# A change to a kernel

A Trainium2 kernel in raw Bass. Each change is traced through the code before it is run; then its result is given, and at the end why.

## The inputs

From the reference program:

~~~python
kernel_name = 'mk_lm_tower_d2_tok_ids512_r4_344c06'
~~~

The reference program's inputs, by name, type and shape:

~~~text
x: int32 [32, 256]
L0_tok_emb_table: float32 [8001, 128]
L0_tok_pos_emb: float32 [1024, 128]
L0_tok_conv_w: float32 [4, 128, 1, 7]
L0_tok_conv_b: float32 [4, 128]
L0_tok_ln_g: float32 [4, 128]
L0_tok_ln_b: float32 [4, 128]
L0_tok_w1: float32 [4, 128, 256]
L0_tok_b1: float32 [4, 256]
L0_tok_grn_w: float32 [4, 256]
L0_tok_grn_b: float32 [4, 256]
L0_tok_w2: float32 [4, 256, 128]
L0_tok_b2: float32 [4, 128]
L0_attn_ln_w: float32 [128]
L0_attn_ln_b: float32 [128]
L0_attn_W_in: float32 [128, 128]
L0_attn_conv_w: float32 [64, 64, 5]
L0_attn_conv_b: float32 [64]
L0_attn_nu_log: float32 [64]
L0_attn_theta_log: float32 [64]
L0_attn_gamma_log: float32 [64]
L0_attn_B_re: float32 [64, 64]
L0_attn_B_im: float32 [64, 64]
L0_attn_C_re: float32 [64, 64]
L0_attn_C_im: float32 [64, 64]
L0_attn_W_out: float32 [128, 64]
L0_attn_b_out: float32 [128]
L0_ffn_gate_w: float32 [128, 16]
L0_ffn_w1: float32 [16, 128, 512]
L0_ffn_b1: float32 [16, 512]
L0_ffn_w2: float32 [16, 512, 128]
L0_ffn_b2: float32 [16, 128]
L0_ffn_sw1: float32 [128, 512]
L0_ffn_sb1: float32 [512]
L0_ffn_sw2: float32 [512, 128]
L0_ffn_sb2: float32 [128]
L1_attn_w_qkv: float32 [128, 384]
L1_attn_b_qkv: float32 [384]
L1_attn_w_dconv: float32 [8, 1, 9, 1]
L1_attn_w_proj: float32 [128, 128]
L1_attn_b_proj: float32 [128]
L1_ffn_Wr: float32 [128, 8]
L1_ffn_br: float32 [8]
L1_ffn_W1: float32 [8, 128, 512]
L1_ffn_b1: float32 [8, 512]
L1_ffn_W2: float32 [8, 512, 128]
L1_ffn_b2: float32 [8, 128]
~~~

## The kernel

This version passes the check below. Parts that the changes do not touch are left out, as marked.

~~~python
from contextlib import ExitStack
import concourse.bass as bass
from concourse import mybir
F32 = mybir.dt.float32
BF16 = mybir.dt.bfloat16
I32 = mybir.dt.int32
ALU = mybir.AluOpType
ACT = mybir.ActivationFunctionType
AX = mybir.AxisListType.X
P = 128
C = 128
T = 8192
SEQ = 256
UNIT = 1024
NU = T // UNIT
UB = UNIT // SEQ
UT = UNIT // P
NT = T // P
L = 4
# ... lines 20 to 32 left out
    def sb(self, name, shape, dt=F32):
        return self.ctx.enter_context(self.nc.sbuf_tensor(f"{self.tag}_{name}", shape, dt))
    def pb(self, name, shape, dt=F32):
        return self.ctx.enter_context(self.nc.psum_tensor(f"{self.tag}_{name}", shape, dt))
    def sem(self, name):
        self.sems.append(self.nc.alloc_semaphore(f"{self.tag}_{name}"))
        return self.sems[-1]
# ... lines 40 to 43 left out
def bc(ap, at, n):
    pat = [list(x) for x in ap.ap]
    pat.insert(at, [0, n])
    return bass.AP(tensor=ap.tensor, offset=ap.offset, ap=pat)
def wait_alone(eng, sem, value, tick):
    eng.wait_ge(sem, value)
    eng.sem_inc(tick, 1)
# ... lines 51 to 73 left out
        rows = s.sb("rows", [P, 2, UT, C])
        posr = s.sb("posr", [P, 2, C])
        posT = s.sb("posT", [P, SEQ])
        ps = s.pb("ps", [P, 2, UNIT])
        ps_pos = s.pb("pspos", [P, SEQ])
        ps_ids = s.pb("psids", [P, NT])
        s_in, s_idf, s_tr, s_idx = s.sem("in"), s.sem("idf"), s.sem("tr"), s.sem("idx")
        s_rows, s_free, s_hT, s_ps = s.sem2("rows"), s.sem2("free"), s.sem2("hT"), s.sem2("ps")
# ... lines 82 to 136 left out
        lg = s.sb("lg", [P, L])
# ... lines 138 to 141 left out
        s_in, s_g, s_mm = s.sem("in"), s.sem("g"), s.sem("mm")
        block = s.block()
        NIN = 10
# ... lines 145 to 183 left out
def convnext_blocks(nc, k, w, hT, table, ybuf2):
    NALL = L * NU
    LAG = 3
    NP = NU // 2
    with Stage(nc, "cnx") as s:
# ... lines 189 to 207 left out
        S = {n: s.sem(n) for n in ("mid", "conv", "cent", "sq", "stat", "stc", "rs", "inv", "norm", "w1", "gelu", "ss", "g",
                                   "gm", "sc", "w2s", "w2", "out", "wl")}
        s_tick = s.sem("tick")
# ... lines 211 to 216 left out
        def seqs(ap):
            return ap.rearrange("p (b t) -> p b t", t=SEQ)
# ... lines 219 to 229 left out
        def one(ap, i):
            return ap[:, i:i + 1] if isinstance(i, int) else ap[:, bass.ds(i, 1)]
# ... lines 232 to 250 left out
        def _(dve):
            def taps(i, some):
                src, dst = seqs(i.unit()), seqs(y[:, i.v, :])
# ... lines 254 to 261 left out
            def step(j, u):
                this, norm, last = Item(j, u, 0), Item(j, u, 1), Item(j, u, 3)
                if last.there:
                    v = last.v
                    dve.wait_ge(S["gm"], last.n + 1)
                    dve.tensor_scalar(gm[:, v, :], ps_gm, 1e-6, None, ALU.add)
                    dve.drain()
                    dve.reciprocal(gm[:, v, :], gm[:, v, :])
                    dve.drain()
                    dve.tensor_tensor(gs[:, v, :, :], g[:, v, :, :], bc(gm[:, v, :], 1, 2), ALU.mult)
                    dve.drain()
                    for h in range(2):
                        scaled = dve.tensor_scalar(gs[:, v, h, :], gs[:, v, h, :], w["gw"][:, last.l, h:h + 1], 1.0,
                                                   ALU.mult, ALU.add)
                    scaled.then_inc(S["sc"], 1)
                if this.there:
                    dve.wait_ge(S["mid"], this.n + 1)
                    taps(this, [t for t in range(KC) if t != mid]).then_inc(S["conv"], 1)
                if norm.there:
                    dve.wait_ge(S["inv"], norm.n + 1)
                    dve.tensor_tensor(yn[:, norm.v, :], y[:, norm.v, :], ps_inv[:, :], ALU.mult)\
                        .then_inc(S["norm"], 1)
            steps(dve, step)
        @block.scalar
        def _(act):
            def middle(i):
                act.activation(y[:, i.v, :], i.unit(), ACT.Identity, bias=one(w["cb"], i.l),
                               scale=w["cw"][:, i.l, mid:mid + 1]).then_inc(S["mid"], 1)
# ... lines 290 to 295 left out
            def step(j, u):
                this, after, wide, small = Item(j, u, 0), Item(j, u, -1), Item(j, u, 1), Item(j, u, 2)
                if after.there:
                    if wide.there:
                        wait_alone(act, S["norm"], wide.n + 1, s_tick)
                    middle(after)
                if this.there:
                    act.wait_ge(S["cent"], this.n + 1)
                    act.activation(ysq[:, this.v, :], ps_c[:, :], ACT.Square).then_inc(S["sq"], 1)
                if wide.there:
                    wait_alone(act, S["w1"], wide.n * 2 + 1, s_tick)
                    act.activation(gl[:, wide.v, 0, :], ps_wide[:, :], ACT.Gelu, bias=w["b1"][:, wide.l, 0:1])\
                        .then_inc(S["gelu"], 1)
                if this.there:
                    act.wait_ge(S["stat"], this.n + 1)
                    act.activation(st[:, this.v, :], ps_c[:, 0:UT], ACT.Copy)\
                        .then_inc(S["stc"], 1)
                if wide.there:
                    act.drain()
                    squares(wide, 0)
                    wait_alone(act, S["w1"], wide.n * 2 + 2, s_tick)
                    act.activation(gl[:, wide.v, 1, :], ps_wide[:, :], ACT.Gelu, bias=w["b1"][:, wide.l, 1:2])\
                        .then_inc(S["gelu"], 1)
                    act.drain()
                    squares(wide, 1).then_inc(S["ss"], 1)
                if small.there:
                    wait_alone(act, S["w2"], small.n + 1, s_tick)
                    act.activation(out[:, small.v, :], ps_out[:, :], ACT.Identity, bias=one(w["b2"], small.l))\
                        .then_inc(S["out"], 1)
            steps(act, step)
        @block.gpsimd
        def _(pool):
# ... lines 328 to 331 left out
            def step(j, u):
                i = Item(j, u, 2)
                if i.there:
                    wait_alone(pool, S["sc"], i.n + 1, s_tick)
                    for h in range(2):
                        last = pool.tensor_tensor(w2s[:, i.v, h, :, :], bc(w["w2"][:, i.l, h, :], 1, UB),
                                                  bc(gs[:, i.v, h, :], 2, C), ALU.mult)
                    last.then_inc(S["w2s"], 1)
                i = Item(j, u, 0)
                if i.there:
                    wait_alone(pool, S["stc"], i.n + 1, s_tick)
                    pool.tensor_scalar(rs[:, i.v, :], st[:, i.v, :], 1e-6, None, ALU.add)
                    pool.drain()
                    pool.tensor_tensor(rs[:, i.v, :], rs[:, i.v, :], k["nhalf"][:, 0:UT], ALU.pow)\
                        .then_inc(S["rs"], 1)
                    if u == 0:
                        if not isinstance(j, int) or j > 0:
                            wait_alone(pool, S["w1"], i.n * 2, s_tick)
                        pool.tensor_copy(w1c[:, :], w["w1"][:, i.l, :]).then_inc(S["wl"], 1)
                i = Item(j, u, 1)
                if i.there:
                    pool.wait_ge(S["ss"], i.n + 1)
                    pool.tensor_tensor(g[:, i.v, :, :], ss[:, i.v, :, :],
                                       k["half"][:, 0:2 * UB].rearrange("p (a b) -> p a b", a=2), ALU.pow)\
                        .then_inc(S["g"], 1)
                i = Item(j, u, 2)
                if i.there:
                    wait_alone(pool, S["out"], i.n + 1, s_tick)
                    pool.tensor_tensor(i.unit(), i.unit(), out[:, i.v, :], ALU.add)
            steps(pool, step)
        @block.tensor
        def _(pe):
# ... lines 364 to 374 left out
            def step(j, u):
                this, wide, small = Item(j, u, 0), Item(j, u, 1), Item(j, u, 2)
                if this.there:
                    pe.wait_ge(S["conv"], this.n + 1)
                    for c in range(2):
                        last = pe.matmul(ps_c[:, c * 512:(c + 1) * 512], k["cent"][:, :],
                                         y[:, this.v, c * 512:(c + 1) * 512], start=True, stop=True)
                    last.then_inc(S["cent"], 1)
                if wide.there:
                    if u == 1:
                        pe.wait_ge(S["wl"], j + 1)
                    pe.wait_ge(S["norm"], wide.n + 1)
                    if small.there:
                        pe.wait_ge(S["gelu"], wide.n * 2)
                    widen(wide, 0)
                if this.there:
                    pe.wait_ge(S["sq"], this.n + 1)
                    for t in range(UT):
                        last = pe.matmul(ps_c[:, t:t + 1], ysq[:, this.v, t * P:(t + 1) * P], k["mean"][:, 0:1],
                                         start=True, stop=True)
                    last.then_inc(S["stat"], 1)
                if wide.there:
                    pe.wait_ge(S["gelu"], wide.n * 2 + 1)
                    widen(wide, 1)
                if small.there:
                    pe.wait_ge(S["w2s"], small.n + 1)
                    narrow(small)
                if this.there:
                    pe.wait_ge(S["rs"], this.n + 1)
                    for t in range(UT):
                        last = pe.matmul(ps_inv[:, t * P:(t + 1) * P], bc(rs[:, this.v, t:t + 1], 1, P)[:, :, 0],
                                         k["ident"][:, :], start=True, stop=True)
                    last.then_inc(S["inv"], 1)
                if wide.there:
                    pe.wait_ge(S["g"], wide.n + 1)
                    if small.there:
                        pe.wait_ge(S["out"], small.n + 1)
                    for h in range(2):
                        last = pe.matmul(ps_gm, k["half_mean"][:, :], g[:, wide.v, h, :], start=(h == 0), stop=(h == 1))
                    last.then_inc(S["gm"], 1)
            steps(pe, step)
S_ = 64
# ... lines 417 to 420 left out
PI = 3.14159265358979
ROUND = 12582912.0
def lru_weights(nc, k, w, d):
    with Stage(nc, "lwt") as s:
# ... lines 425 to 437 left out
        bn = s.sb("bn", [P, S_])
# ... lines 439 to 444 left out
        ps = s.pb("ps", [P, 8, 512])
        s_in, s_ex, s_lm, s_q, s_sin = s.sem("in"), s.sem("ex"), s.sem("lm"), s.sem("q"), s.sem("sin")
        s_bn, s_cc, s_t, s_bnT, s_m, s_cwt, s_wit = (s.sem(n) for n in ("bn", "cc", "t", "bnT", "m", "cwt", "wit"))
        block = s.block()
        NIN = 21
# ... lines 450 to 532 left out
                dve.tensor_copy(w["bc"][:, n, :], ps[:, 4, n * P:(n + 1) * P])
# ... lines 534 to 556 left out
def lru_block(nc, k, w, hT, x2T, lg, xrows, ybuf):
    NP = NU // 2
    W = SEQ + 4
    with Stage(nc, "lru") as s:
# ... lines 561 to 576 left out
        bs = s.sb("bs", [P, 2, UT, 6])
        ba = s.sb("ba", [P, 2, UT, 2])
        rb = s.sb("rb", [P, 2, UT])
        x2 = tb
        x2c = s.sb("x2c", [P, 2, UNIT])
        ps = s.pb("ps", [P, 2, 4, 512])
        names = ("hx", "sq", "T1", "htk", "rs", "x1", "z", "hx1", "Tz", "zT", "win", "V2", "gx", "A", "t", "u", "scan",
                 "q", "p", "y", "o", "wo", "h1", "bn", "rb", "x2", "T2", "x2T", "x2c", "lg", "lgc", "st", "sx", "sy")
        S = {n: s.sem2(n) for n in names}
        s_pad, s_tick = s.sem("pad"), s.sem("tick")
        block = s.block()
        flat = lambda ap: ap.rearrange("p a b -> p (a b)")
        seqs = lambda ap: ap.rearrange("p (b t) -> p b t", t=SEQ)
        def bank(u, n, rows=slice(0, P)):
            return ps[rows, u, n:n + 2, :].rearrange("p a b -> p (a b)")
        @block.sync
        def _(sp):
            with sp.Fori(0, NP) as j:
                for u in range(2):
                    rows = lambda t: t[bass.ds(j * 2 * UNIT + u * UNIT, UNIT), :].rearrange("(t p) c -> p t c", p=P)
# ... lines 597 to 605 left out
        def _(act):
            with act.Fori(0, NP) as j:
# ... lines 608 to 621 left out
                for u in range(2):
# ... lines 623 to 625 left out
                    act.activation(V2[0:S_, u, :, 2:2 + SEQ], seqs(bank(u, 2, slice(0, S_))), ACT.Identity,
                                   bias=w["bin"][0:S_, 0:1])
                    act.activation(V2[S_:P, u, :, 1:1 + SEQ], seqs(bank(u, 2, slice(0, S_))), ACT.Identity,
                                   bias=w["bin"][0:S_, 0:1]).then_inc(S["V2"][u], 1)
                    act.activation(gx[:, u, :], bank(u, 2, slice(S_, P)), ACT.Gelu,
                                   bias=w["bin"][S_:P, 0:1]).then_inc(S["gx"][u], 1)
# ... lines 632 to 637 left out
        def _(pool):
# ... lines 639 to 642 left out
            nh = k["nhalf"][:, 0:UT]
            with pool.Fori(0, NP) as j:
                for u in range(2):
                    mean, sq = st[:, u, 0:UT], st[:, u, UT:2 * UT]
# ... lines 647 to 681 left out
                    pool.tensor_tensor(rb[:, u, :], rb[:, u, :], nh, ALU.pow).then_inc(S["rb"][u], 1)
# ... lines 683 to 740 left out
        def _(pe):
# ... lines 742 to 744 left out
            with pe.Fori(0, NP) as j:
# ... lines 746 to 768 left out
                for u in range(2):
                    pe.wait_ge(S["V2"][u], j + 1)
                    for c in range(2):
                        for n in range(3):
                            rows = slice(0, P if n < 2 else S_)
# ... lines 774 to 807 left out
CH = 512
CT = CH // P
SEG = P // E0
# ... lines 811 to 815 left out
        ps = s.pb("ps", [P, 2, 512])
# ... lines 817 to 850 left out
def select_and_shared(nc, k, d, x2T, pT, idx, shared):
    with Stage(nc, "sel") as s:
# ... lines 853 to 868 left out
        one = s.sb("one", [P, T // SEG])
# ... lines 870 to 887 left out
        s_in, s_set, s_tick = s.sem("in"), s.sem("set"), s.sem("tick")
# ... lines 889 to 919 left out
            pool.tensor_tensor(same[:, :], lower[:, :], k["ident"][:, :], ALU.add)
# ... lines 921 to 938 left out
        def _(dve):
# ... lines 940 to 942 left out
            dve.wait_ge(s_in, 64)
            dve.drain()
            with dve.Fori(0, NCH // 2) as j:
# ... lines 946 to 958 left out
                for u in range(2):
                    dve.wait_ge(s_out[u], j + 1)
                    dst = shared[:, bass.ds(j * 2 * CT + u * CT, CT), :]
# ... lines 962 to 978 left out
            dve.tensor_tensor_scan(rk[:, :], one[:, :], gt[:, :], 0.0, ALU.mult, ALU.add).then_inc(s_cs, 1)
# ... lines 980 to 1010 left out
            for e in range(4):
                for a in range(4):
                    src = ls[32 * e:32 * e + 32, :, :, a:16:4, e]
                    dst = idx[32 * a:32 * a + 32, :, :].rearrange("p (q e) g -> p q e g", e=4)[:, :, e, :]
                    dve.scalar_tensor_tensor(dst, src[:, :, 1, :], float(P), src[:, :, 0, :], ALU.mult, ALU.add)
        @block.tensor
        def _(pe):
            pe.wait_ge(s_in, 64)
            pe.wait_ge(s_set, 1)
            with pe.Fori(0, NCH // 2) as j:
# ... lines 1021 to 1023 left out
                for u in range(2):
                    for m in range(HT):
                        pe.wait_ge(s_gel[m], 2 * j + u)
                        pe.matmul(psh[:, m, :], w1[:, m * P:(m + 1) * P],
                                  x2T[:, bass.ds(j * 2 * CH + u * CH, CH)], start=True, stop=True).then_inc(s_hid[m], 1)
# ... lines 1029 to 1064 left out
def experts_choice(nc, k, d, idx, xrows, ybuf):
    with Stage(nc, "moe") as s:
# ... lines 1067 to 1072 left out
        xT = s.sb("xT", [P, 2, CH])
# ... lines 1074 to 1078 left out
        S = {n: s.sem2(n) for n in ("w", "x", "T", "xT", "out", "y", "add", "free")}
        s_hid = [s.sem(f"hid{n}") for n in range(HT)]
        s_gel = [s.sem(f"gel{n}") for n in range(HT)]
        s_tick = s.sem("tick")
# ... lines 1083 to 1086 left out
        def _(sp):
            def load(e, u):
# ... lines 1089 to 1093 left out
                ):
                    sp.dma_start(dst, src, allow_slow_non_contiguous=True).then_inc(S["w"][u], 16)
# ... lines 1096 to 1102 left out
        def _(pool):
# ... lines 1104 to 1109 left out
            def scatter(u):
                for t in range(CT):
                    pool.indirect_dma_start(ybuf, bass.IndirectOffsetOnAxis(ap=idc[:, u, t:t + 1], axis=0),
# ... lines 1113 to 1116 left out
            with pool.Fori(0, NE2 - 1) as j:
                for u in range(2):
                    pool.wait_ge(S["y"][u], j + 1)
                    wait_alone(pool, S["add"][1 - u], (j + u) * 16 * CT, s_tick)
                    scatter(u)
                    wait_alone(pool, S["add"][u], (j + 1) * 16 * CT, s_tick)
                    pool.tensor_copy(idc[:, u, :], idx[:, bass.ds(2 * j + 2 + u, 1), :].rearrange("p a g -> p (a g)"))
# ... lines 1124 to 1130 left out
        def _(act):
            with act.Fori(0, NE2) as j:
                for u in range(2):
                    act.wait_ge(S["w"][u], (j + 1) * 16 * NW)
                    for m in range(HT):
                        act.wait_ge(s_hid[m], 2 * j + u + 1)
                        act.activation(hs[:, u, m, :], psh[:, m, :], ACT.Gelu_apprx_tanh, bias=b1[:, u, m:m + 1])\
                            .then_inc(s_gel[m], 1)
        @block.vector
        def _(dve):
            with dve.Fori(0, NE2) as j:
                for u in range(2):
                    dve.wait_ge(S["T"][u], j + 1)
                    dve.tensor_copy(xT[:, u, :], psx[:, u, :]).then_inc(S["xT"][u], 1)
                for u in range(2):
# ... lines 1146 to 1150 left out
                    for t in range(CT):
                        last = dve.tensor_scalar(yo[:, u, t, :], yo[:, u, t, :],
                                                 xg[:, u, t, bass.ds(2 * j + u + C, 1)], None, ALU.mult)
                    last.then_inc(S["y"][u], 1)
        @block.tensor
        def _(pe):
            with pe.Fori(0, NE2) as j:
                for u in range(2):
                    pe.wait_ge(S["x"][u], (j + 1) * 16 * CT)
                    for t in range(CT):
                        last = pe.transpose(psx[:, u, t * P:(t + 1) * P], xg[:, u, t, 0:C], k["ident"][:, :])
                    last.then_inc(S["T"][u], 1)
                for u in range(2):
                    pe.wait_ge(S["w"][u], (j + 1) * 16 * NW)
                    pe.wait_ge(S["xT"][u], j + 1)
                    for m in range(HT):
                        pe.wait_ge(s_gel[m], 2 * j + u)
                        pe.matmul(psh[:, m, :], w1[:, u, m * P:(m + 1) * P], xT[:, u, :], start=True,
                                  stop=True).then_inc(s_hid[m], 1)
                for u in range(2):
                    pe.wait_ge(S["y"][u], j)
                    for m in range(HT):
                        pe.wait_ge(s_gel[m], 2 * j + u + 1)
                    for t in range(CT):
                        for m in range(HT):
                            last = pe.matmul(pso[:, u, t * P:(t + 1) * P], hs[:, u, m, t * P:(t + 1) * P],
                                             w2[:, u, m, :], start=(m == 0), stop=(m == HT - 1))
                    last.then_inc(S["out"][u], 1)
NH, HD = 8, C // 8
KD = 9
E1 = 8
CAP1 = 2560
ROW1 = C + 1 + E1
# ... lines 1184 to 1200 stand in the diff
        qk = s.sb("qk", [P, 2, UT, 2 * C])
# ... lines 1202 to 1209 stand in the diff
        ro = s.sb("ro", [P, 2, UT, NH])
# ... lines 1211 to 1254 stand in the diff
                for u in range(2):
# ... lines 1256 to 1281 stand in the diff
                               pattern=[[-HD, NH], [0, HD]], channel_multiplier=1)
            pool.drain()
# ... lines 1284 to 1352 stand in the diff
                                      bc(bq[:, 0:2 * C], 1, UT), ALU.add).then_inc(S["qk"][u], 1)
                for u in range(2):
                    dve.wait_ge(S["V"][u], j + 1)
                    dve.tensor_tensor(v[:, u, :, :], bank(u, 0).rearrange("p (t n) -> p t n", n=C),
                                      bc(bq[:, 2 * C:3 * C], 1, UT), ALU.add).then_inc(S["v"][u], 1)
                    dve.wait_ge(S["sq"][u], j + 1)
# ... lines 1359 to 1365 stand in the diff
                    dve.wait_ge(S["at"][u], j + 1)
# ... lines 1367 to 1383 stand in the diff
                    dve.drain()
                    dve.scalar_tensor_tensor(on[:, u, :, :], v[:, u, :, :], 0.5, on[:, u, :, :], ALU.mult,
                                             ALU.add).then_inc(S["o2"][u], 1)
                for u in range(2):
                    dve.wait_ge(S["osq"][u], j + 1)
                    dve.tensor_reduce(ro[:, u, :, :], sq[:, u, :, 0:C].rearrange("p t (h e) -> p t h e", e=HD), AX,
                                      ALU.add).then_inc(S["oss"][u], 1)
# ... lines 1391 to 1419 stand in the diff
                for t in range(UT):
                    last = pe.transpose(tile(u, n, t), src(t), k["ident"][:, :])
                last.then_inc(done, 1)
# ... lines 1423 to 1432 stand in the diff
                    last.then_inc(S["QK"][u], 1)
                for u in range(2):
                    pe.wait_ge(S["qk"][u], j + 1)
# ... lines 1436 to 1451 stand in the diff
                                             v[:, u, 2 * b + t, :], start=(t == 0), stop=(t == 1))
                    last.then_inc(S["at"][u], 1)
                for u in range(2):
                    pe.wait_ge(S["am"][u], j + 1)
                    pe.wait_ge(S["qT"][u], j + 1)
                    for t in range(UT):
# ... lines 1458 to 1477 stand in the diff
    with Stage(nc, "rte") as s:
        A = lambda n, dt=F32: s.sb(n, [P, NT, E1], dt)
        pr, one1, one2, tmp = A("pr"), A("one1"), A("one2"), A("tmp")
        both, run, reset = (s.sb(n, [P, E1, NT]) for n in ("both", "run", "reset"))
        rank = s.sb("rank", [P, E1])
        ranki = s.sb("ranki", [P, E1], I32)
        base = s.sb("base", [P, E1])
        basei = s.sb("basei", [P, E1], I32)
        m = s.sb("m", [P, 2, NT])
        f = s.sb("f", [P, NT])
        kp = s.sb("kp", [P, 2, NT])
        slot = s.sb("slot", [P, 2, NT])
        dump = s.sb("dump", [P, 2, NT])
        numi = s.sb("numi", [P, 2, NT], I32)
        sloti = s.sb("sloti", [P, 2, NT], I32)
        before = s.sb("before", [P, P])
        rows = s.sb("rows", [P, 2, UT, ROW1])
        at = s.sb("at", [P, 2, 2, UT], I32)
        ps = s.pb("ps", [P, 512])
        s_set, s_sub, s_exp, s_run, s_pos, s_slot = (s.sem(n) for n in ("set", "sub", "exp", "run", "pos", "slot"))
        s_row, s_put, s_tick = s.sem2("row"), s.sem2("put"), s.sem("tick")
# ... lines 1499 to 1501 left out
        def _(pool):
            pool.memset(before[:, :], 1.0)
            pool.memset(reset[:, :, :], 1.0)
            pool.iota(ranki[:, :], pattern=[[-1, E1]], base=E1, channel_multiplier=0)
            pool.iota(basei[:, :], pattern=[[CAP1, E1]], base=0, channel_multiplier=0)
# ... lines 1507 to 1513 left out
            pool.tensor_copy(dump[:, :, :], numi[:, :, :]).then_inc(s_set, 1)
            pool.wait_ge(s_slot, 1)
            with pool.Fori(0, NU // 2) as j:
                for u in range(2):
                    wait_alone(pool, s_put[u], j * 16 * 2 * UT, s_tick)
                    pool.tensor_copy(at[:, u, :, :], sloti[:, :, bass.ds(j * 2 * UT + u * UT, UT)])
                    wait_alone(pool, s_row[u], j + 1, s_tick)
                    pool.drain()
                    for t in range(UT):
                        for q in range(2):
                            pool.indirect_dma_start(table,
                                                    bass.IndirectOffsetOnAxis(ap=at[:, u, q, t:t + 1], axis=0),
                                                    rows[:, u, t, :], None).then_inc(s_put[u], 16)
# ... lines 1527 to 1533 left out
        def _(dve):
            dve.wait_ge(s_set, 1)
            dve.tensor_reduce(f[:, :], lg[:, :, :], AX, ALU.max)
            dve.drain()
            dve.tensor_tensor(pr[:, :, :], lg[:, :, :], bc(f[:, :], 2, E1), ALU.subtract).then_inc(s_sub, 1)
# ... lines 1539 to 1541 left out
            dve.reciprocal(f[:, :], f[:, :])
            dve.drain()
            dve.tensor_tensor(pr[:, :, :], pr[:, :, :], bc(f[:, :], 2, E1), ALU.mult)
# ... lines 1545 to 1564 left out
            dve.tensor_tensor(run[:, :, :], run[:, :, :], both[:, :, :], ALU.subtract).then_inc(s_run, 1)
# ... lines 1566 to 1610 left out
            with dve.Fori(0, NU // 2) as j:
                for u in range(2):
                    dve.wait_ge(s_put[u], j * 16 * 2 * UT)
                    dve.tensor_copy(rows[:, u, :, :], x4[:, bass.ds(j * 2 * UT + u * UT, UT), :]).then_inc(s_row[u], 1)
        @block.tensor
        def _(pe):
            pe.wait_ge(s_set, 1)
# ... lines 1618 to 1621 left out
def top2_experts(nc, k, d, table, ybuf2, out):
    NC1 = CAP1 // CH
    with Stage(nc, "mo2") as s:
# ... lines 1625 to 1630 left out
        xT = s.sb("xT", [P, 2, CH])
# ... lines 1632 to 1636 left out
        S = {n: s.sem2(n) for n in ("w", "x", "T", "xT", "out", "y", "add", "wfree")}
        s_hid = [s.sem(f"hid{n}") for n in range(HT)]
        s_gel = [s.sem(f"gel{n}") for n in range(HT)]
        s_tick, s_o = s.sem("tick"), s.sem("o")
# ... lines 1641 to 1646 left out
        def _(sp):
            def load(e, u):
# ... lines 1649 to 1653 left out
                ):
                    sp.dma_start(dst, src, allow_slow_non_contiguous=True).then_inc(S["w"][u], 16)
# ... lines 1656 to 1666 left out
            sp.dma_start(out.rearrange("a b c -> (a b) c"), ybuf2[0:T, :]).then_inc(s_o, 16)
            sp.wait_ge(s_o, 16)
        @block.gpsimd
        def _(pool):
            with pool.Fori(0, NE2) as j:
                for i in range(BODY):
                    u = i % 2
                    wait_alone(pool, S["y"][u], j * HALF + i // 2 + 1, s_tick)
                    if i % NC1 == 0:
                        for q in range(2):
                            wait_alone(pool, S["add"][q], (j * HALF + (i + 1 - q) // 2) * 16 * CT, s_tick)
# ... lines 1678 to 1692 left out
        def _(dve):
            with dve.Fori(0, NE2) as j:
                def evac(i):
                    u = i % 2
                    dve.wait_ge(S["T"][u], j * HALF + i // 2 + 1)
                    dve.tensor_copy(xT[:, u, :], psx[:, u, :]).then_inc(S["xT"][u], 1)
# ... lines 1699 to 1750 left out
def tower(nc, d, out):
    xrows = nc.dram_tensor("xrows", [T, ROW], F32, kind="Internal").ap()
    ybuf = nc.dram_tensor("ybuf", [T, C], F32, kind="Internal").ap()
    ybuf2 = nc.dram_tensor("ybuf2", [T + CAP1, C], F32, kind="Internal").ap()
    table = nc.dram_tensor("table", [DUMP + 2 * T, ROW1], F32, kind="Internal").ap()
    part = lambda tag: {n[len(tag):]: a for n, a in d.items() if n.startswith(tag)}
    with Stage(nc, "top") as s:
        k = {n: s.sb(n, [P, P]) for n in ("ident", "cent", "mean", "ones", "half_mean")}
        k["nhalf"] = s.sb("nhalf", [P, 64])
# ... lines 1760 to 1771 left out
        x4 = big[:, :].rearrange("p (t c) -> p t c", c=ROW1)
        lg = s.sb("lg", [P, NT, E0])
# ... lines 1774 to 1781 left out
        shared = hT[:, :].rearrange("p (t c) -> p t c", c=C)
# ... lines 1783 to 1814 left out
~~~

## The check

Each version is built for the chip and then run in the instruction-level simulator with its race detector on. The run must end, and the outputs must be finite and agree with the reference within bounds. A version can fail by a data race, a semaphore race, a deadlock, NaN or inf, wrong values, a read of memory that it has not written, or a refusal by the build. The simulator fills memory that was never written with NaN and refuses most reads of bytes that still belong to an earlier tile.

## Change 1, to the kernel above

~~~diff
--- before.py
+++ after.py
@@ -1184,17 +1184,19 @@
 DUMP = E1 * CAP1
 def attention_block(nc, k, d, shared, ybuf, x4, lg, ybuf2):
     NP = NU // 2
-    W = SEQ + KD - 1
+    BAND = 3 * P
     with Stage(nc, "att") as s:
         wq = s.sb("wq", [P, 3 * C])
         bq = s.sb("bq", [P, 3 * C])
-        bv = s.sb("bv", [P, 1])
-        wd = s.sb("wd", [P, KD])
+        wd = s.sb("wd", [P, NH, KD])
+        band = s.sb("band", [P, NH, BAND])
         wp = s.sb("wp", [P, C])
         bp = s.sb("bp", [P, C])
         wr = s.sb("wr", [P, E1])
         br = s.sb("br", [P, E1])
+        eps = s.sb("eps", [P, 1])
         mask = s.sb("mask", [P, P])
+        h3 = s.sb("h3", [P, 2, UT, C])
         ht = s.sb("ht", [P, 2, UT, C])
         xa = s.sb("xa", [P, 2, UT, C])
         xT = s.sb("xT", [P, 2, UNIT])
@@ -1202,8 +1204,6 @@
         sq = s.sb("sq", [P, 2, UT, 2 * C])
         rr = s.sb("rr", [P, 2, UT, 2 * NH])
         v = s.sb("v", [P, 2, UT, C])
-        vp = s.sb("vp", [P, 2, UB, W])
-        dc = s.sb("dc", [P, 2, UNIT])
         qT = s.sb("qT", [P, 2, UNIT])
         am = s.sb("am", [P, 2, UB, P])
         on = s.sb("on", [P, 2, UT, C])
@@ -1211,44 +1211,73 @@
         bs = s.sb("bs", [P, 2, UT, 6])
         ba = s.sb("ba", [P, 2, UT, 2])
         rb = s.sb("rb", [P, 2, UT])
+        nb = s.sb("nb", [P, 2, UT])
         cT, x4T = xT, qT
         ps = s.pb("ps", [P, 2, 4, 512])
-        names = ("ld", "h3", "bn", "rb", "xn", "Tx", "xT", "QK", "qk", "sq", "ssq", "rr", "kn", "V", "v", "vT", "vp",
+        names = ("ld", "h3", "bn", "sd", "rb", "xn", "Tx", "xT", "QK", "qk", "sq", "ssq", "rt", "kn", "V", "v",
                  "Tq", "qT", "at", "am", "dc", "o", "o2", "osq", "oss", "ro", "on", "To", "cT", "pr", "h4", "hb", "bn2",
-                 "rb2", "x4", "x4c", "T4", "x4T", "lg", "lgc", "sy")
+                 "sd2", "rb2", "x4", "x4c", "T4", "x4T", "lg", "lgc", "sy")
         S = {n: s.sem2(n) for n in names}
-        s_in, s_set, s_tick, s_mask = s.sem("in"), s.sem("set"), s.sem("tick"), s.sem("mask")
+        s_in, s_tick, s_mask, s_zero, s_band = (s.sem(n) for n in ("in", "tick", "mask", "zero", "band"))
         block = s.block()
         flat = lambda ap: ap.rearrange("p a b -> p (a b)")
-        seqs = lambda ap: ap.rearrange("p (b t) -> p b t", t=SEQ)
         bank = lambda u, n, m=2: ps[:, u, n:n + m, :].rearrange("p a b -> p (a b)")
-        NIN = 9
+        NIN = 8
+        DH = 5
+        def rows(t, j, u):
+            return t[bass.ds(j * 2 * UNIT + u * UNIT, UNIT), :].rearrange("(t p) c -> p t c", p=P)
+        def pairs(eng, step):
+            with eng.Fori(0, NP - 1) as j:
+                step(j, True)
+            step(NP - 1, False)
+        def build_band(eng, heads):
+            for tap in range(KD):
+                o = P + KD // 2 - tap
+                for h in heads:
+                    last = eng.scalar_tensor_tensor(band[:, h, o:o + P], k["ident"][:, :], wd[:, h, tap:tap + 1],
+                                                    band[:, h, o:o + P], ALU.mult, ALU.add)
+                if tap < KD - 1:
+                    eng.drain()
+            last.then_inc(s_band, 1)
         @block.sync
         def _(sp):
-            one = lambda a: a.rearrange("(p a) -> p a", a=1)
             for dst, src in (
-                (wq[:, :], d["w_qkv"]), (bq[:, :], bc(d["b_qkv"], 0, P)), (bv[:, :], one(d["b_qkv"][2 * C:3 * C])),
-                (wd[:, :], bc(d["w_dconv"].rearrange("h a k b -> h (a k b)"), 1, HD)),
+                (wq[:, :], d["w_qkv"]), (bq[:, :], bc(d["b_qkv"], 0, P)),
+                (wd[:, :, :], bc(d["w_dconv"].rearrange("h a k b -> h (a k b)"), 0, P)),
                 (wp[:, :], d["w_proj"]), (bp[:, :], bc(d["b_proj"], 0, P)), (wr[:, :], d["Wr"]),
                 (br[:, :], bc(d["br"], 0, P)),
             ):
                 sp.dma_start(dst, src, allow_slow_non_contiguous=True).then_inc(s_in, 16)
-            with sp.Fori(0, NP) as j:
-                for u in range(2):
-                    rows = lambda t: t[bass.ds(j * 2 * UNIT + u * UNIT, UNIT), :].rearrange("(t p) c -> p t c", p=P)
-                    sp.wait_ge(S["sy"][u], j * 16)
-                    sp.wait_ge(S["x4"][u], j)
-                    sp.dma_start(ht[:, u, :, :], rows(ybuf)).then_inc(S["ld"][u], 16)
-                for u in range(2):
-                    rows = lambda t: t[bass.ds(j * 2 * UNIT + u * UNIT, UNIT), :].rearrange("(t p) c -> p t c", p=P)
+            for u in range(2):
+                sp.dma_start(h3[:, u, :, :], rows(ybuf, 0, u)).then_inc(S["ld"][u], 16)
+            def step(j, more):
+                if more:
+                    for u in range(2):
+                        sp.wait_ge(S["hb"][u], j + 1)
+                        sp.dma_start(h3[:, u, :, :], rows(ybuf, j + 1, u)).then_inc(S["ld"][u], 16)
+                for u in range(2):
                     sp.wait_ge(S["h4"][u], j + 1)
-                    sp.dma_start(rows(ybuf2), ht[:, u, :, :]).then_inc(S["sy"][u], 16)
+                    sp.dma_start(rows(ybuf2, j, u), ht[:, u, :, :]).then_inc(S["sy"][u], 16)
+            pairs(sp, step)
             for u in range(2):
                 sp.wait_ge(S["sy"][u], 16 * NP)
         @block.scalar
         def _(act):
             act.wait_ge(s_in, 16 * (NIN - 1))
+            def normalize(u, src, done):
+                for t in range(UT):
+                    last = act.activation(xa[:, u, t, :], src[:, u, t, :], ACT.Identity, scale=rb[:, u, t:t + 1],
+                                          bias=nb[:, u, t:t + 1])
+                last.then_inc(done, 1)
+            act.wait_ge(s_zero, 1)
             with act.Fori(0, NP) as j:
+                for u in range(2):
+                    act.wait_ge(S["bn"][u], j + 1)
+                    act.activation(rb[:, u, :], ba[:, u, :, 1], ACT.Sqrt, bias=eps[:, 0:1]).then_inc(S["sd"][u], 1)
+                for u in range(2):
+                    act.wait_ge(S["rb"][u], j + 1)
+                    act.wait_ge(S["x4c"][u], j)
+                    normalize(u, h3, S["xn"][u])
                 for u in range(2):
                     act.wait_ge(S["Tx"][u], j + 1)
                     act.activation(xT[:, u, :], bank(u, 0), ACT.Copy).then_inc(S["xT"][u], 1)
@@ -1256,26 +1285,35 @@
                     act.wait_ge(S["qk"][u], j + 1)
                     act.activation(sq[:, u, :, :], qk[:, u, :, :], ACT.Square).then_inc(S["sq"][u], 1)
                 for u in range(2):
-                    act.wait_ge(S["vT"][u], j + 1)
-                    if u == 0:
-                        act.wait_ge(s_set, 1)
-                    act.activation(vp[:, u, :, KD // 2:KD // 2 + SEQ], seqs(bank(u, 2)), ACT.Identity,
-                                   bias=bv[:, 0:1]).then_inc(S["vp"][u], 1)
+                    act.wait_ge(S["ssq"][u], j + 1)
+                    act.activation(rr[:, u, :, :], rr[:, u, :, :], ACT.Sqrt).then_inc(S["rt"][u], 1)
                 for u in range(2):
                     act.wait_ge(S["Tq"][u], j + 1)
                     act.activation(qT[:, u, :], bank(u, 0), ACT.Copy).then_inc(S["qT"][u], 1)
-                act.drain()
                 for u in range(2):
                     act.wait_ge(S["o2"][u], j + 1)
                     act.activation(sq[:, u, :, 0:C], on[:, u, :, :], ACT.Square).then_inc(S["osq"][u], 1)
                 for u in range(2):
+                    act.wait_ge(S["oss"][u], j + 1)
+                    act.activation(ro[:, u, :, :], ro[:, u, :, :], ACT.Sqrt).then_inc(S["ro"][u], 1)
+                for u in range(2):
+                    act.wait_ge(S["To"][u], j + 1)
+                    act.activation(cT[:, u, :], bank(u, 0), ACT.Copy).then_inc(S["cT"][u], 1)
+                for u in range(2):
+                    act.wait_ge(S["bn2"][u], j + 1)
+                    act.activation(rb[:, u, :], ba[:, u, :, 1], ACT.Sqrt, bias=eps[:, 0:1]).then_inc(S["sd2"][u], 1)
+                for u in range(2):
+                    act.wait_ge(S["rb2"][u], j + 1)
+                    normalize(u, ht, S["x4"][u])
+                for u in range(2):
                     act.wait_ge(S["T4"][u], j + 1)
-                    act.activation(x4T[:, u, :], bank(u, 2), ACT.Copy).then_inc(S["x4T"][u], 1)
+                    act.activation(x4T[:, u, :], bank(u, 0), ACT.Copy).then_inc(S["x4T"][u], 1)
                 act.drain()
         @block.gpsimd
         def _(pool):
-            pool.memset(vp[:, :, :, :], 0.0).then_inc(s_set, 1)
-            pool.memset(mask[:, :], 1.0)
+            pool.memset(band[:, :, :], 0.0)
+            pool.memset(eps[:, :], 1e-5)
+            pool.memset(mask[:, :], 1.0 / PI).then_inc(s_zero, 1)
             pool.drain()
             blocks = mask[:, :].rearrange("p (h e) -> p h e", e=HD)
             pool.affine_select(out=blocks, in_=blocks, compare_op=ALU.is_ge, fill=0.0, base=0,
@@ -1284,69 +1322,53 @@
             pool.affine_select(out=blocks, in_=blocks, compare_op=ALU.is_ge, fill=0.0, base=HD - 1,
                                pattern=[[HD, NH], [0, HD]], channel_multiplier=-1).then_inc(s_mask, 1)
             pool.wait_ge(s_in, 16 * (NIN - 1))
-            def rsqrt(dst, src, eps):
-                if eps:
-                    pool.tensor_scalar(dst, src, eps, None, ALU.add)
-                    pool.drain()
-                    src = dst
-                return src
-            nh = k["nhalf"]
-            with pool.Fori(0, NP) as j:
-                for u in range(2):
-                    wait_alone(pool, S["ld"][u], (j + 1) * 16, s_tick)
-                    pool.tensor_tensor(ht[:, u, :, :], ht[:, u, :, :],
-                                       shared[:, bass.ds(j * 2 * UT + u * UT, UT), :], ALU.add).then_inc(S["h3"][u], 1)
-                for u in range(2):
-                    wait_alone(pool, S["bn"][u], j + 1, s_tick)
-                    rsqrt(rb[:, u, :], ba[:, u, :, 1], 1e-5)
-                    pool.tensor_tensor(rb[:, u, :], rb[:, u, :], nh[:, 0:UT], ALU.pow).then_inc(S["rb"][u], 1)
-                for u in range(2):
-                    pool.wait_ge(S["xn"][u], j + 1)
-                    pool.tensor_tensor(ht[:, u, :, :], ht[:, u, :, :], bc(bp[:, :], 1, UT), ALU.add)\
+            def residual(j, u):
+                wait_alone(pool, S["ld"][u], (j + 1) * 16, s_tick)
+                pool.tensor_tensor(h3[:, u, :, :], h3[:, u, :, :],
+                                   shared[:, bass.ds(j * 2 * UT + u * UT, UT), :], ALU.add).then_inc(S["h3"][u], 1)
+            for u in range(2):
+                residual(0, u)
+            build_band(pool, range(DH, NH))
+            def step(j, more):
+                for u in range(2):
+                    wait_alone(pool, S["xn"][u], j + 1, s_tick)
+                    if not isinstance(j, int) or j > 0:
+                        wait_alone(pool, S["sy"][u], j * 16, s_tick)
+                    pool.tensor_tensor(ht[:, u, :, :], h3[:, u, :, :], bc(bp[:, :], 1, UT), ALU.add)\
                         .then_inc(S["hb"][u], 1)
-                for u in range(2):
-                    pool.wait_ge(S["ssq"][u], j + 1)
-                    pool.tensor_tensor(rr[:, u, :, :], rr[:, u, :, :], bc(nh[:, 0:2 * NH], 1, UT), ALU.pow)
-                    pool.drain()
-                    pool.tensor_scalar(rr[:, u, :, 0:NH], rr[:, u, :, 0:NH], 1.0 / PI, None, ALU.mult)\
-                        .then_inc(S["rr"][u], 1)
-                for u in range(2):
-                    pool.wait_ge(S["oss"][u], j + 1)
-                    pool.tensor_tensor(ro[:, u, :, :], ro[:, u, :, :], bc(nh[:, 0:NH], 1, UT), ALU.pow)\
-                        .then_inc(S["ro"][u], 1)
-                for u in range(2):
-                    wait_alone(pool, S["bn2"][u], j + 1, s_tick)
-                    rsqrt(rb[:, u, :], ba[:, u, :, 1], 1e-5)
-                    pool.tensor_tensor(rb[:, u, :], rb[:, u, :], nh[:, 0:UT], ALU.pow).then_inc(S["rb2"][u], 1)
+                if more:
+                    for u in range(2):
+                        residual(j + 1, u)
                 for u in range(2):
                     wait_alone(pool, S["x4"][u], j + 1, s_tick)
                     pool.tensor_copy(x4[:, bass.ds(j * 2 * UT + u * UT, UT), 0:C], xa[:, u, :, :])\
                         .then_inc(S["x4c"][u], 1)
+            pairs(pool, step)
         @block.vector
         def _(dve):
-            def norm_stats(u, done):
+            def norm_stats(src, u, done):
                 for t in range(UT):
-                    dve.bn_stats(bs[:, u, t, :], ht[:, u, t, :])
+                    dve.bn_stats(bs[:, u, t, :], src[:, u, t, :])
                 dve.drain()
                 for t in range(UT):
                     last = dve.bn_aggr(ba[:, u, t, :], bs[:, u, t, :])
                 last.then_inc(done, 1)
-            def normalize(u, done):
-                for t in range(UT):
-                    last = dve.tensor_scalar(xa[:, u, t, :], ht[:, u, t, :], ba[:, u, t, 0:1], rb[:, u, t:t + 1],
-                                             ALU.subtract, ALU.mult)
-                last.then_inc(done, 1)
+            def norm_factors(u, ready, j, done):
+                dve.wait_ge(ready, j + 1)
+                dve.reciprocal(rb[:, u, :], rb[:, u, :])
+                dve.drain()
+                dve.scalar_tensor_tensor(nb[:, u, :], ba[:, u, :, 0], -1.0, rb[:, u, :], ALU.mult, ALU.mult)\
+                    .then_inc(done, 1)
             heads = lambda ap: ap.rearrange("p t (h e) -> p (t h) e", e=HD)
             dve.wait_ge(s_in, 16 * (NIN - 1))
             dve.wait_ge(s_mask, 1)
+            build_band(dve, range(DH))
             with dve.Fori(0, NP) as j:
                 for u in range(2):
                     dve.wait_ge(S["h3"][u], j + 1)
-                    norm_stats(u, S["bn"][u])
-                for u in range(2):
-                    dve.wait_ge(S["rb"][u], j + 1)
-                    dve.wait_ge(S["x4c"][u], j)
-                    normalize(u, S["xn"][u])
+                    norm_stats(h3, u, S["bn"][u])
+                for u in range(2):
+                    norm_factors(u, S["sd"][u], j, S["rb"][u])
                 for u in range(2):
                     dve.wait_ge(S["QK"][u], j + 1)
                     dve.tensor_tensor(qk[:, u, :, :], bank(u, 0, 4).rearrange("p (t n) -> p t n", n=2 * C),
@@ -1359,7 +1381,9 @@
                     dve.tensor_reduce(rr[:, u, :, :].rearrange("p t h -> p (t h)"), heads(sq[:, u, :, :]), AX,
                                       ALU.add).then_inc(S["ssq"][u], 1)
                 for u in range(2):
-                    dve.wait_ge(S["rr"][u], j + 1)
+                    dve.wait_ge(S["rt"][u], j + 1)
+                    dve.reciprocal(rr[:, u, :, :], rr[:, u, :, :])
+                    dve.drain()
                     kk = qk[:, u, :, C:2 * C].rearrange("p t (h e) -> p t h e", e=HD)
                     dve.tensor_tensor(kk, kk, bc(rr[:, u, :, NH:2 * NH], 3, HD), ALU.mult).then_inc(S["kn"][u], 1)
                 for u in range(2):
@@ -1367,17 +1391,7 @@
                     dve.tensor_tensor(am[:, u, :, :], bank(u, 2, 1).rearrange("p (b n) -> p b n", n=P),
                                       bc(mask[:, :], 1, UB), ALU.mult).then_inc(S["am"][u], 1)
                 for u in range(2):
-                    dve.wait_ge(S["vp"][u], j + 1)
-                    dst = seqs(dc[:, u, :])
-                    dve.tensor_scalar(dst, vp[:, u, :, 0:SEQ], wd[:, 0:1], None, ALU.mult)
-                    for t in range(1, KD):
-                        dve.drain()
-                        last = dve.scalar_tensor_tensor(dst, vp[:, u, :, t:t + SEQ], wd[:, t:t + 1], dst, ALU.mult,
-                                                        ALU.add)
-                    last.then_inc(S["dc"][u], 1)
-                for u in range(2):
                     dve.wait_ge(S["o"][u], j + 1)
-                    oo = on[:, u, :, :].rearrange("p t (h e) -> p (t h) e", e=HD)
                     dve.tensor_tensor(on[:, u, :, :].rearrange("p t (h e) -> p t h e", e=HD),
                                       bank(u, 0).rearrange("p (t h e) -> p t h e", e=HD, h=NH),
                                       bc(rr[:, u, :, 0:NH], 3, HD), ALU.mult)
@@ -1391,29 +1405,32 @@
                 for u in range(2):
                     dve.wait_ge(S["ro"][u], j + 1)
                     oo = on[:, u, :, :].rearrange("p t (h e) -> p (t h) e", e=HD)
-                    dve.tensor_tensor(oo, oo, bc(ro[:, u, :, :].rearrange("p t h -> p (t h)"), 2, HD), ALU.mult)\
+                    dve.reciprocal(ro[:, u, :, :], ro[:, u, :, :])
+                    dve.drain()
+                    dve.tensor_tensor(oo, oo, bc(ro[:, u, :, :].rearrange("p t h -> p (t h)"), 2, HD), ALU.mult)
+                    dve.drain()
+                    dve.wait_ge(S["dc"][u], j + 1)
+                    oo = on[:, u, :, :].rearrange("p t (h e) -> p t h e", e=HD)
+                    dve.tensor_tensor(oo, oo, bank(u, 2).rearrange("p (h t e) -> p t h e", e=HD, h=NH), ALU.add)\
                         .then_inc(S["on"][u], 1)
-                for u in range(2):
-                    dve.wait_ge(S["To"][u], j + 1)
-                    dve.tensor_tensor(cT[:, u, :], bank(u, 2), dc[:, u, :], ALU.add).then_inc(S["cT"][u], 1)
                 for u in range(2):
                     dve.wait_ge(S["pr"][u], j + 1)
                     dve.wait_ge(S["hb"][u], j + 1)
-                    dve.tensor_tensor(flat(ht[:, u, :, :]), bank(u, 0), flat(ht[:, u, :, :]), ALU.add)\
+                    dve.tensor_tensor(flat(ht[:, u, :, :]), bank(u, 2), flat(ht[:, u, :, :]), ALU.add)\
                         .then_inc(S["h4"][u], 1)
                     dve.drain()
-                    norm_stats(u, S["bn2"][u])
-                for u in range(2):
-                    dve.wait_ge(S["rb2"][u], j + 1)
-                    normalize(u, S["x4"][u])
+                    norm_stats(ht, u, S["bn2"][u])
+                for u in range(2):
+                    norm_factors(u, S["sd2"][u], j, S["rb2"][u])
                 for u in range(2):
                     dve.wait_ge(S["lg"][u], j + 1)
                     dve.tensor_tensor(lg[:, bass.ds(j * 2 * UT + u * UT, UT), :],
-                                      ps[:, u, 0, 0:UT * E1].rearrange("p (t e) -> p t e", e=E1),
+                                      ps[:, u, 2, 0:UT * E1].rearrange("p (t e) -> p t e", e=E1),
                                       bc(br[:, :], 1, UT), ALU.add).then_inc(S["lgc"][u], 1)
         @block.tensor
         def _(pe):
             pe.wait_ge(s_in, 16 * (NIN - 1))
+            pe.wait_ge(s_band, 2)
             tile = lambda u, n, t: ps[:, u, n + t // 4, (t % 4) * P:(t % 4 + 1) * P]
             cols = lambda ap, t: ap[:, t * P:(t + 1) * P]
             def transposes(u, n, src, done):
@@ -1423,10 +1440,10 @@
             with pe.Fori(0, NP) as j:
                 for u in range(2):
                     pe.wait_ge(S["xn"][u], j + 1)
+                    transposes(u, 0, lambda t: xa[:, u, t, :], S["Tx"][u])
+                for u in range(2):
+                    pe.wait_ge(S["xT"][u], j + 1)
                     pe.wait_ge(S["lgc"][u], j)
-                    transposes(u, 0, lambda t: xa[:, u, t, :], S["Tx"][u])
-                for u in range(2):
-                    pe.wait_ge(S["xT"][u], j + 1)
                     for t in range(UT):
                         last = pe.matmul(ps[:, u, t // 2, (t % 2) * 2 * C:(t % 2 + 1) * 2 * C], cols(xT[:, u, :], t),
                                          wq[:, 0:2 * C], start=True, stop=True)
@@ -1436,16 +1453,11 @@
                     for t in range(UT):
                         last = pe.matmul(tile(u, 0, t), cols(xT[:, u, :], t), wq[:, 2 * C:3 * C], start=True, stop=True)
                     last.then_inc(S["V"][u], 1)
-                    for c in range(2):
-                        last = pe.matmul(ps[:, u, 2 + c, :], wq[:, 2 * C:3 * C], xT[:, u, c * 512:(c + 1) * 512],
-                                         start=True, stop=True)
-                    last.then_inc(S["vT"][u], 1)
                 for u in range(2):
                     pe.wait_ge(S["v"][u], j + 1)
                     transposes(u, 0, lambda t: qk[:, u, t, 0:C], S["Tq"][u])
                 for u in range(2):
                     pe.wait_ge(S["kn"][u], j + 1)
-                    pe.wait_ge(S["vp"][u], j + 1)
                     for b in range(UB):
                         for t in range(2):
                             last = pe.matmul(ps[:, u, 2, b * P:(b + 1) * P], qk[:, u, 2 * b + t, C:2 * C],
@@ -1458,20 +1470,31 @@
                         last = pe.matmul(tile(u, 0, t), cols(qT[:, u, :], t), am[:, u, t // 2, :], start=True, stop=True)
                     last.then_inc(S["o"][u], 1)
                 for u in range(2):
+                    for h in range(NH):
+                        vh = v[:, u, :, h * HD:(h + 1) * HD]
+                        vs = vh.rearrange("p (b s) e -> p b s e", s=2)
+                        out = bank(u, 2)[:, h * P:(h + 1) * P].rearrange("p (t e) -> p t e", e=HD)
+                        outs = out.rearrange("p (b s) e -> p b s e", s=2)
+                        pe.matmul(out, band[:, h, P:2 * P], vh, start=True, stop=False)
+                        pe.matmul(outs[:, :, 0, :], band[:, h, 0:P], vs[:, :, 1, :], start=False, stop=False)
+                        last = pe.matmul(outs[:, :, 1, :], band[:, h, 2 * P:3 * P], vs[:, :, 0, :],
+                                         start=False, stop=True)
+                    last.then_inc(S["dc"][u], 1)
+                for u in range(2):
                     pe.wait_ge(S["on"][u], j + 1)
-                    transposes(u, 2, lambda t: on[:, u, t, :], S["To"][u])
+                    transposes(u, 0, lambda t: on[:, u, t, :], S["To"][u])
                 for u in range(2):
                     pe.wait_ge(S["cT"][u], j + 1)
                     for t in range(UT):
-                        last = pe.matmul(tile(u, 0, t), cols(cT[:, u, :], t), wp[:, :], start=True, stop=True)
+                        last = pe.matmul(tile(u, 2, t), cols(cT[:, u, :], t), wp[:, :], start=True, stop=True)
                     last.then_inc(S["pr"][u], 1)
                 for u in range(2):
                     pe.wait_ge(S["x4"][u], j + 1)
-                    transposes(u, 2, lambda t: xa[:, u, t, :], S["T4"][u])
+                    transposes(u, 0, lambda t: xa[:, u, t, :], S["T4"][u])
                 for u in range(2):
                     pe.wait_ge(S["x4T"][u], j + 1)
                     for t in range(UT):
-                        last = pe.matmul(ps[:, u, 0, t * E1:(t + 1) * E1], cols(x4T[:, u, :], t), wr[:, :],
+                        last = pe.matmul(ps[:, u, 2, t * E1:(t + 1) * E1], cols(x4T[:, u, :], t), wr[:, :],
                                          start=True, stop=True)
                     last.then_inc(S["lg"][u], 1)
 def route(nc, k, x4, lg, table):
~~~

### Trace

1. Hunks, in order.
 - Allocation: `bv`, `vp`, `dc` go. `wd` becomes [P,8,9]; `band` [P,8,384], `eps`, `h3`, `nb` come.
 - Semaphores: `vT`, `vp`, `rr`, `s_set` go; `sd`, `sd2`, `rt`, `s_zero`, `s_band` come. NIN is 8.
 - Helpers: `rows`, `pairs`, `build_band`.
 - sync: preloads `h3`, later loads gated by `hb`.
 - scalar: square roots, both normalizations, `cT`.
 - gpsimd: memsets, part of the band, residual one trip ahead, `hb`, `x4c`.
 - vector: reciprocals, `nb`, the convolution added into `on`.
 - tensor: `dc` matmuls in banks 2 and 3; To/T4 move to banks 0 and 1, pr/lg to bank 2 onward.

2. Input count. The sync tuple holds wq, bq, wd, wp, bp, wr, br: seven DMAs, 112 increments. `16 * (NIN - 1)` is 112. The source `bc(..., 0, P)` has shape [128,8,9], matching `wd`.

3. Does the band hold the right taps? `o = 132 - tap` runs from 132 to 124, so the last column used is at most 259, below 384. With identity, band[k, h, 132-tap+k] = w[h,tap]. For `band[:, h, P:2 * P]`, output m takes k = m+tap-4, which is the old `vp[..., t:t+SEQ]` with four pad columns. For output tile 0 from source tile 1, m = k+132-tap, hence columns 0:P. For output tile 1 from source tile 0, m = k-124-tap, hence columns 2P:3P. Both match `outs[:, :, 0, :]` with `vs[:, :, 1, :]` and the reverse. Sequence ends get nothing, the same as zero padding. `v` already carries the bias from `bq[2C:3C]`, replacing `bv`.

4. Who writes band first? Pool memsets all of it, then `pool.drain()`. Vector starts after `s_mask`, which follows the drain; heads 0 to 4 are its own, 5 to 7 are Pool's. Each tap reads and writes a slice overlapping the previous tap's, with a drain between taps. Each engine increments `s_band` once and PE waits for 2, so neither increment alone can meet it. On Pool each core touches only its own 16 partitions, so the Trainium skill's stale-read warning for GPSIMD (another core's partitions) does not bite. Pool's `scalar_tensor_tensor` has only SBUF operands. The Trainium skill does not say whether that form is refused on Pool; this stays a residual risk.

5. Is `eps` written before ScalarE reads it? Its memset precedes the mask memset carrying `s_zero`. Each Q7 core takes the next instruction only after its share of the previous one, and completion needs all eight, so `act.wait_ge(s_zero, 1)` covers it.

6. `dc` accumulation. `bank(u, 2)` is 1024 columns; head h takes 128, so heads 0-3 lie in bank 2 and 4-7 in bank 3. The first matmul has start=True over all 128 columns; the next two add to 64 columns each where bits are set. Head 1's start clears head 0's bits, but head 0 is finished and its data stays. Columns with s=0 receive their last write with `stop=False`. Does that spoil them? The Trainium skill's PSUM page says `last_mm` has no observable effect, so the sum is right. Lengths agree: 8*16 and 4*16, and no output crosses a bank.

7. PSUM reuse for unit u.
 - Tx writes banks 0-1 without `lgc`: their last reader was ScalarE's `x4T` copy, and PE waited on `x4T` before lg.
 - QK writes all four banks: it waits for `xT` and `lgc >= j`, which closes the lg read in bank 2.
 - V waits `qk`, Tq waits `v`, and the KV product in bank 2 follows `qk` and `kn`.
 - o in banks 0-1 waits `qT` and `am`; `am` also frees bank 2 before `dc`.
 - To in banks 0-1 waits `on`, issued after the o and `dc` reads.
 - pr in banks 2-3 waits `cT`, downstream of `on`. T4 waits `x4`, after `cT`. lg in bank 2 waits `x4T`, downstream of `rb2`, `bn2` and `h4`.
 No two engines meet in a bank.

8. `h3` and `ld`. NP is 4. Preload: ld=16. Pool `residual(0)` waits 16. In trip 0 sync waits hb=1 and loads trip 1: ld=32; Pool's `residual(1)` waits (1+1)*16=32. Trip 2 reaches 64, used by `residual(3)`; the final step loads nothing. Do other readers still hold `h3` when it is overwritten? `hb` follows `xn`, ScalarE's read, which follows `rb` and `bn`, so Vector's reads are done as well. Pool's read of its own `h3` sum in `hb` is ordered through `h3`, `bn`, `sd`, `rb`, `xn`.

9. `ht` and `sy`. Pool writes `ht` after sy >= j*16. At j=0 in the loop this is 0; at 3 it is 48, the three earlier stores. ScalarE's x4 reading of `ht` was passed in the preceding `x4c` step. Sync issues store j after h4 >= j+1, then in the next trip waits for hb, which needs store j; that store is already issued, so no cycle.

10. `xa`, `rb`, `nb`, `ba`. The xn write waits `x4c >= j`, and ScalarE has passed T4, PE's last read. The x4 write follows Tx. `sd2` overwrites `rb` after ScalarE's own xn reads. Vector rewrites `nb` only after `sd` or `sd2`, each later on ScalarE than the previous normalization. Vector's new `ba` at the next trip follows `sd2`. `nb = (mean * -1) * rstd` gives (x-mean)*rstd, matching the removed form.

11. Removed drain before osq. `sq` is overwritten there, but ScalarE has passed `ssq`, so Vector's read is complete. At the next trip the `oss` wait serves likewise. `rr` and `ro` are handed over by `ssq`/`rt` and `oss`/`ro`, and reciprocal is followed by drain before use. The factor 1/PI now sits in `mask`, and reaches `on` through `am`; the `0.5*v` term is not scaled, as formerly.

12. `on` addition. `"p (h t e) -> p t h e"` turns head-major PSUM into the layout of `on`, partition plus three dims. It reads one PSUM tensor and one SBUF tensor. `cT` is then the transpose of the sum, equal to the old transposed `on` plus `dc`. Vector waits on `dc` before the next `v` is written, so PE's reads of `v` are closed.

13. Deadlock order. ScalarE: sd, xn, xT, sq, rt, qT, osq, ro, cT, sd2, x4, x4T. Vector: bn, rb, qk, v/ssq, kn, am, o2, oss, on, h4/bn2, rb2, lgc. PE: Tx, QK, V, Tq, at, o, dc, To, pr, T4, lg. Each wait points to an item earlier in the round. Pool's hb needs only xn and the old store; its residual needs a load gated by hb, then x4. No cycle. No wait remains on the removed semaphores in the printed lines.

14. Space. Added: 12288+8192+64+4+252 = 20800 bytes. Removed: 8448+8192+4 = 16644. Growth is 4156. The stage itself is about 113.6 KB; the top-level lines are partly left out, so the total cannot be formed. `bass.ds` with a plain integer in the last `pairs` step rests on the builder.

15. Weighing. No ordering or value fault is found. The riskiest new access is the convolution in banks 2 and 3, closed by `pe.wait_ge(S["am"][u], j + 1)` before it and `dve.wait_ge(S["dc"][u], j + 1)` after it. The leftover doubt is build legality or space. The forecast is a pass.

Verdict before the run: it passes the check (chance of passing: 77 in 100).

### Result

The version was refused by the build.

~~~text
ValueError: I-3320: Engine Pool is invalid for TensorScalarPtr instruction. Must be DVE. A scalar_tensor_tensor runs only on the Vector engine (DVE), and the compiler refuses the program. Use nc.vector.scalar_tensor_tensor
  line 1813, in tower: attention_block(nc, k, {**part("L1_attn_"), **part("L1_ffn_")}, shared, ybuf, x4, lg8, ybuf2)
  line 1312, in attention_block: @block.gpsimd
  line 1331, in _: build_band(pool, range(DH, NH))
  line 1237, in build_band: last = eng.scalar_tensor_tensor(band[:, h, o:o + P], k["ident"][:, :], wd[:, h, tap:tap + 1],
~~~

## Trying a fix

Step 4 found it: whether Pool may run `scalar_tensor_tensor` was left as a residual risk. I-3320 refuses it, through `build_band(pool, range(DH, NH))`. A repair must build heads 5 to 7 on Vector too, so `s_band` reaches 1 and PE must wait for 1.

~~~diff
--- before.py
+++ after.py
@@ -1224,5 +1224,4 @@
         bank = lambda u, n, m=2: ps[:, u, n:n + m, :].rearrange("p a b -> p (a b)")
         NIN = 8
-        DH = 5
         def rows(t, j, u):
             return t[bass.ds(j * 2 * UNIT + u * UNIT, UNIT), :].rearrange("(t p) c -> p t c", p=P)
@@ -1329,5 +1328,4 @@
             for u in range(2):
                 residual(0, u)
-            build_band(pool, range(DH, NH))
             def step(j, more):
                 for u in range(2):
@@ -1363,5 +1361,5 @@
             dve.wait_ge(s_in, 16 * (NIN - 1))
             dve.wait_ge(s_mask, 1)
-            build_band(dve, range(DH))
+            build_band(dve, range(NH))
             with dve.Fori(0, NP) as j:
                 for u in range(2):
@@ -1431,5 +1429,5 @@
         def _(pe):
             pe.wait_ge(s_in, 16 * (NIN - 1))
-            pe.wait_ge(s_band, 2)
+            pe.wait_ge(s_band, 1)
             tile = lambda u, n, t: ps[:, u, n + t // 4, (t % 4) * P:(t % 4 + 1) * P]
             cols = lambda ap, t: ap[:, t * P:(t + 1) * P]
~~~

Vector builds all eight heads after `s_mask` and the seven inputs, with a drain between taps; its last instruction raises `s_band` to the 1 that PE awaits. No tile is added. The build had already passed the sync and scalar blocks and `residual(0, u)`, so an integer in `bass.ds` is accepted. Still unproved are the build of the rest of the Pool block and of the Vector and PE blocks, chiefly the strided `dc` matmuls, and the simulated run. A pass is likelier than not. Chance of passing: 80 in 100.

The patched version passed the check.

The run confirms that the refusal is gone and that the rest of the change passes with it, though not on a chip. The patch cures the fault, giving up the split of the band's work between Pool and Vector. "A repair must build heads 5 to 7 on Vector too" is too strong: Pool could likely multiply and add with two `tensor_tensor` calls and a scratch tile, which no run tested.

## Why change 1 failed

The rule comes from the build's message: this operation belongs to the Vector engine, and operands that all lie in SBUF do not make it legal on Pool. Before the change every tap of the convolution after the first was written directly as `dve.scalar_tensor_tensor`, so no generic `eng` could carry it to another engine.

On a chip. The build refuses this version, so no program exists and nothing reaches a chip.

The trace in hindsight. Step 4 reached the exact place, "Pool's `scalar_tensor_tensor` has only SBUF operands", but tested where the operands lie instead of whether Pool has the operation. It then left the legality as "a residual risk", and step 15 forecast a pass. The printed code gave a warning: every direct `scalar_tensor_tensor` in it is under `dve`, while Pool's compute calls are `tensor_tensor`, `tensor_scalar`, `tensor_copy`, `memset`, `iota` and `affine_select`. In the printed lines the call reached through a generic `eng` was new to Pool. That pattern only raises the suspicion; the rule itself comes from the message.

Step 14 is sound. It states about 113.6 KB for the stage without showing a sum, but the printed `s.sb` lines of the stage add up to 113636 bytes per partition, which bears it out. Its 20800 added bytes and 16644 removed bytes do recount, giving a growth of 4156. The order and PSUM steps named no second fault, and the patched version passes with the PSUM lines unchanged.

To carry over. When a helper that takes `eng` splits work between Vector and Pool, expand it for each engine and check that each operation exists there before tracing its data. `scalar_tensor_tensor` is accepted on Vector only.
